# Vision selective state-space layer followed by a leaky-integrate-and-fire layer

A Trainium2 kernel in raw Bass, and a series of changes to it. Each change is traced through the code, then its result is given.

The kernel walks over images from `b = -1` to `B`, with images 1 to 6 in a `Fori` loop, and over `K` = 6 chunks of `T` = 384 pixels with 16 state steps each; loading the next image, preparing the next chunk, scanning, post-processing and the second layer overlap. The tensor engine fills four PSUM `work` banks in turn, and `filled` and `emptied` semaphores per bank order each fill against the engine that copies it out. The scalar engine copies banks and evaluates functions, the vector engine takes statistics and writes the residual into `img`, and the pool engine does clamps and scalings. The sync engine loads `xin` and stores the tile `ot`, whose reuse is ordered by `s_out`, raised by 16 for each store. `hold` adds an increment of a spare semaphore between a wait and the next instruction when `b` is a loop register.

## The inputs

The reference program's inputs, by name, type and shape:

~~~text
x: float32 [8, 48, 48, 256]
L0_conv_W_in: float32 [256, 1024]
L0_conv_conv_k: float32 [3, 3, 1, 512]
L0_conv_W_xproj: float32 [512, 40]
L0_conv_W_dt: float32 [8, 512]
L0_conv_b_dt: float32 [512]
L0_conv_A_log: float32 [16]
L0_conv_Dskip: float32 [512]
L0_conv_W_dtN: float32 [512, 16]
L0_conv_b_dtN: float32 [16]
L0_conv_ln_g: float32 [512]
L0_conv_ln_b: float32 [512]
L0_conv_W_out: float32 [512, 256]
L0_conv_b_out: float32 [256]
L1_conv_W: float32 [256, 256]
L1_conv_b: float32 [256]
~~~

## The kernel

This version passes the check below. Parts that the changes do not touch are left out, as marked.

~~~python
from contextlib import ExitStack
import concourse.bass as bass
from concourse import mybir
F32 = mybir.dt.float32
BF16 = mybir.dt.bfloat16
ALU = mybir.AluOpType
ACT = mybir.ActivationFunctionType
B, H, W, C = 8, 48, 48, 256
D, NS, RANK = 512, 16, 8
GROUP = 8
P = 128
CH, DC = C // P, D // P
ROWS = 8
T = ROWS * W
K = H // ROWS
NT = T // P
HW = H * W
HALO = (ROWS + 2) * W
WP = W + 2
TAPS = 9
LN_EPS = GN_EPS = 1e-5
EXP_CAP = float(2 ** 60)
PART_ROW = (0, 64, 96)
DT_ROW = 32
XP_ROWS = PART_ROW[2] + NS
NWORK = 4
NHT = 4
PRE, POST, L1, TIN, GN1 = "pre", "post", "l1", "tin", "gn1"
L1_CHUNKS = {1: (0, 1), 2: (2, 3), 3: (4, 5)}
TIN_CHUNKS = {2: (0, 1), 3: (2, 3), 4: (4, 5)}
CONV_PARTS = {2: [(0, 0, 7)], 3: [(0, 7, 9), (1, 0, 5)], 4: [(1, 5, 9), (2, 0, 3)],
# ... lines 32 to 86 left out
def bank_turns():
    turns, fills = {}, [0] * NWORK
    for b in range(-1, B + 1):
        for k in range(K):
            n = 0
            for s in range(NS):
                for kind, name in groups(k, s):
                    if kind in does(b, k):
                        turns[b, k, name] = (n % NWORK, fills[n % NWORK])
                        fills[n % NWORK] += 1
                    n += 1
    return turns
TURNS = bank_turns()
def turn(b, k, name):
    back = 0
    while k < 0:
        k, back = k + K, back + 1
    if isinstance(b, int):
        return TURNS.get((b - back, k, name))
    known = {i: TURNS[i - back, k, name] for i in range(1, B - 1) if (i - back, k, name) in TURNS}
    bank, last = known[B - 2]
    growth = last - known[B - 3][1]
    assert all(known[i] == (bank, last - (B - 2 - i) * growth) for i in known)
    assert last - (B - 3) * growth >= 0
    return bank, b * growth + (last - (B - 2) * growth)
def vssm_lif_kernel(nc, x, w_in, conv_k, w_xproj, w_dt, b_dt, a_log, dskip, w_dtn, b_dtn, ln_g, ln_b,
                    w_out, b_out, w1, b1, out):
    ctx = ExitStack()
    with ctx:
        def sb(name, shape, dt=F32):
            return ctx.enter_context(nc.sbuf_tensor(name, shape, dt))
        def sem(name):
            return ctx.enter_context(nc.semaphore(name))
# ... lines 120 to 181 left out
        work = ctx.enter_context(nc.psum_tensor("work", [P, NWORK, 512], F32))
        ht = ctx.enter_context(nc.psum_tensor("ht", [P, NHT, 512], F32))
# ... lines 184 to 202 left out
        s_dec = sem("decay_ready")
        s_u = sem("scan_input_ready")
        s_scan = sem("scans_done")
        s_ht = sem("states_transposed")
# ... lines 207 to 214 left out
        s_lif = sem("lif_steps")
        s_out = sem("out_tile_stored")
        s_edge = sem("xn_edge_zeroed")
        s_hold = {e: sem(f"{e}_wait_held") for e in ("pool", "act", "dve")}
        block = ctx.enter_context(nc.Block())
        def need(eng, s, value):
            if not isinstance(value, int) or value > 0:
                eng.wait_ge(s, value)
        def hold(name, eng, b):
            if not isinstance(b, int):
                eng.sem_inc(s_hold[name], 1)
        def await_filled(eng, b, k, name):
            at = turn(b, k, name)
            if at is not None:
                eng.wait_ge(filled[at[0]], at[1] + 1)
                return at[0]
        def await_emptied(eng, b, k, name):
            at = turn(b, k, name)
            if at is not None:
                eng.wait_ge(emptied[at[0]], at[1] + 1)
        def claim(pe, b, k, name):
            i, before = turn(b, k, name)
            need(pe, emptied[i], before)
            return i
        def img_par(b, d=0):
            return (b + d + 2) % 2
        def walk(eng, iteration):
            for k in range(2, K):
                iteration(-1, k)
            for k in range(K):
                iteration(0, k)
            with eng.Fori(1, B - 1, 1) as b:
                for k in range(K):
                    iteration(b, k)
            for k in range(K):
                iteration(B - 1, k)
            for k in range(4):
                iteration(B, k)
        x_v = x.rearrange("b (k r) w c -> b k (r w) c", r=ROWS)
        out_v = out.rearrange("b (k r) w c -> b k (r w) c", r=ROWS)
        @block.sync
        def _(sp):
            def load(dst, src):
                sp.dma_start(dst, src, allow_slow_non_contiguous=True).then_inc(s_w, 16)
            def load_x(b, kc, d):
                before = {0: 4 - K, 1: 2, 2: 2, 3: 3, 4: 3, 5: 4}[kc]
                await_filled(sp, b, before, f"ti{(kc - 1) % K}_1")
                sp.dma_start(xin[:, :, :], x_v[b + d, kc].rearrange("(m p) c -> p m c", p=P)).then_inc(s_xin, 16)
            load_x(-1, 0, 1)
            load(win[:, :, :], w_in.rearrange("(h p) n -> p h n", p=P))
            for c in range(DC):
                sp.dma_start(taps[:, c, :], conv_k.rearrange("i j o d -> d (i j o)")[c * P:(c + 1) * P, :],
                             allow_slow_non_contiguous=True).then_inc(s_w, 16)
            load(wx[:, :, :], w_xproj.rearrange("(c p) n -> p c n", p=P))
            load(wn[:, :, :], w_dtn.rearrange("(c p) n -> p c n", p=P))
            load(wo[:, :, :], w_out.rearrange("(c p) n -> p c n", p=P))
            for v, t in ((b_dt, bdt), (dskip, skip), (ln_g, gamma), (ln_b, beta), (b_out, bo), (b1, b1c)):
                load(t[:, :], v.rearrange("(c p) -> p c", p=P))
            load(a_raw[:, :], a_log.rearrange("(o n) -> o n", o=1).to_broadcast([P, NS]))
            sp.dma_start(w1s[:, :, :], w1.rearrange("(h p) n -> p h n", p=P)).then_inc(s_w1, 16)
            sp.wait_ge(s_set_pool, 1)
            load(wdt[DT_ROW:DT_ROW + RANK, :], w_dt)
            for r in PART_ROW:
                load(bn_rows[r:r + NS, :], b_dtn.rearrange("(n o) -> n o", o=1))
            def store(b, kc):
                await_emptied(sp, b, {0: 1, 1: 1, 2: 2, 3: 2, 4: 3, 5: 3}[kc], f"to{kc}_1")
                sp.dma_start(out_v[b - 1, kc].rearrange("(m p) c -> p m c", p=P),
                             ot[:, :, :]).then_inc(s_out, 16)
            def iteration(b, k):
                do = does(b, k)
                tin = TIN_CHUNKS.get(k, ()) if TIN in do else ()
                l1 = L1_CHUNKS.get(k, ()) if L1 in do else ()
                for n in range(2):
                    if tin and not (isinstance(b, int) and b == -1 and tin[n] == 0):
                        load_x(b, tin[n], 1)
                    if l1:
                        store(b, l1[n])
            walk(sp, iteration)
            sp.wait_ge(s_out, B * K * 16)
        N_W = (1 + DC + 3 + 6 + 1 + 1 + 3) * 16
        @block.gpsimd
        def _(pool):
            g = nc.gpsimd
            g.memset(wdt[:, :], 0.0)
            g.memset(wxp[:, :, :], 0.0)
            g.memset(wnp[:, :, :], 0.0)
            g.memset(one_hot[:, :], 0.0)
            g.memset(half_neg[:, :], -0.5)
            g.memset(xhp[:, :, :, :], 0.0)
            g.memset(volt[:, :, :], 0.0)
            g.memset(ident[:, :], 0.0)
# ... lines 306 to 320 left out
            for c in range(DC):
                g.tensor_scalar(skip_diag[:, c, :], ident[:, :], skip[:, c:c + 1], None, ALU.mult)
                for t in range(TAPS):
                    last = g.tensor_scalar(conv_diag[:, c, t, :], ident[:, :], taps[:, c, t:t + 1], None, ALU.mult)
            last.then_inc(s_set_pool, 1)
            def scale_input(w, e, b, k):
                await_emptied(pool, b, k, f"gv{w}")
                g.tensor_tensor(gn_rs[w][:, :], gn_ve[w][:, :], half_neg[:, 0:CH], ALU.pow).then_inc(s_gpl[w], 1)
                pool.wait_ge(s_gpl[w], e * 3 + 1)
                g.tensor_tensor(gn_mr[w][:, :], gn_mu[w][:, :], gn_rs[w][:, :], ALU.mult).then_inc(s_gpl[w], 1)
                pool.wait_ge(s_gpl[w], e * 3 + 2)
                hold("pool", pool, b)
                g.tensor_scalar(gn_nb[w][:, :], gn_mr[w][:, :], -1.0, 0.0, ALU.mult, ALU.add).then_inc(s_gpl[w], 1)
            def zero_edges(b, k):
                k1 = (k + 1) % K
                if k1 in (0, K - 1):
                    await_filled(pool, b, k - 1, f"z{DC - 1}")
                    hold("pool", pool, b)
                    edge = slice(0, W) if k1 == 0 else slice(HALO - W, HALO)
                    g.memset(xn[:, k1 % 3, :, edge], 0.0).then_inc(s_edge, 1)
            def scan_input(b, k, n, ahead):
                kq = (k + ahead) % K
                i = (b * K + k + ahead) * NS + n
                j = (kq * NS + n) % 3
                await_emptied(pool, b, k - 1 if n == 1 else k, f"bb{n}")
                need(pool, s_y, 3 * (i - 2))
                if n == 0:
                    await_emptied(pool, b, k, f"cv{DC - 1}")
                g.tensor_tensor(st[:, j, :, :], xc[:, kq % 2, :, :],
                                bbc[:, j, :].unsqueeze(1).to_broadcast([P, DC, T]),
                                ALU.mult).then_inc(s_u, 1)
            def split(b, k):
                q1 = b * K + k + 1
                kq = (k + 1) % K
                par = kq % 2
                await_emptied(pool, b, k, "dn")
                await_filled(pool, b, k - 1, f"bb{NS - 1}")
                _, r2, r3 = PART_ROW
                hold("pool", pool, b)
                g.tensor_copy(bparts[:, par, :], bprod[:, :]).then_inc(s_split, 1)
                pool.wait_ge(s_split, q1 * 5 + 1)
                g.tensor_tensor(bprod[r2:XP_ROWS, :], bprod[r2:XP_ROWS, :], bparts[r2:XP_ROWS, par, :],
                                ALU.subtract).then_inc(s_split, 1)
                pool.wait_ge(s_split, q1 * 5 + 2)
                hold("pool", pool, b)
                g.tensor_copy(bparts[r2:XP_ROWS, par, :], bprod[r2:XP_ROWS, :]).then_inc(s_split, 1)
                pool.wait_ge(s_split, q1 * 5 + 3)
                g.tensor_tensor(bprod[r3:XP_ROWS, :], bprod[r3:XP_ROWS, :], bparts[r3:XP_ROWS, par, :],
                                ALU.subtract).then_inc(s_split, 1)
                pool.wait_ge(s_split, q1 * 5 + 4)
                hold("pool", pool, b)
                g.tensor_copy(bparts[r3:XP_ROWS, par, :], bprod[r3:XP_ROWS, :]).then_inc(s_split, 1)
                pool.wait_ge(s_split, q1 * 5 + 5)
            def iteration(b, k):
                do = does(b, k)
                q0 = b * K + k - 1
                p0 = (k - 1) % 2
                for s in range(NS):
# ... lines 379 to 384 left out
                    if s == 1 and POST in do:
# ... lines 386 to 389 left out
                        pool.wait_ge(s_lnp, q0 * 6 + 2)
                        hold("pool", pool, b)
                        g.tensor_scalar(ln_nb[:, :], ln_mr[:, :], -1.0, 0.0, ALU.mult, ALU.add).then_inc(s_lnp, 1)
                    if s == 2 and POST in do:
                        pool.wait_ge(s_lnp, q0 * 6 + 3)
                        hold("pool", pool, b)
                        for m in range(NT):
                            g.tensor_scalar(y[:, p0, m, :], y[:, p0, m, :], ln_rs[:, m:m + 1], ln_nb[:, m:m + 1],
                                            ALU.mult, ALU.add).then_inc(s_lnp, 1)
                    if s == 9 and PRE in do:
                        pool.wait_ge(s_exp, b * K + k + 2)
                        dn = dt[:, (k + 1) % 2, :, :]
                        hold("pool", pool, b)
                        g.tensor_scalar(dn, dn, EXP_CAP, 0.0, ALU.min, ALU.max).then_inc(s_cap, 1)
                    if s == 13 and POST in do:
                        yg = y[:, p0, :, :].rearrange("p m d -> p (m d)").rearrange("p (c t) -> p c t", c=DC)
                        for c in range(DC):
                            await_emptied(pool, b, k, f"z{c}")
                            await_emptied(pool, b, k, f"bt{c}")
                            g.tensor_tensor(zs[:, c, :], zs[:, c, :], yg[:, c, :], ALU.mult).then_inc(s_yz, 1)
                    if s == 12 and PRE in do:
                        split(b, k)
                    if s == 15 and k == 4 and TIN in do:
                        scale_input(0, b + 1, b, k)
                    if s == 3 and k == 1 and GN1 in do:
                        await_filled(pool, b, 1 - K, "b1")
                        pool.wait_ge(s_setp, 1)
                        await_filled(pool, b, 3 - K, "l5_1")
                        scale_input(1, b - 1, b, k)
                        pool.wait_ge(s_gpl[1], (b - 1) * 3 + 3)
                        hold("pool", pool, b)
                        for h in range(CH):
                            last = g.tensor_scalar(w1s[:, h, :], w1t[:, h, :], gn_rs[1][:, h:h + 1], 0.0,
                                                   ALU.mult, ALU.add)
                        last.then_inc(s_w1s, 1)
            walk(pool, iteration)
        @block.scalar
        def _(act):
            a = nc.scalar
            TABLES = "natural_log_exp_and_others"
            a.preload_act_table_set(TABLES)
            act.wait_ge(s_w, N_W)
            a.activation(neg_a[:, :], a_raw[:, :], ACT.Exp).then_inc(s_set_act, 1)
            def iteration(b, k):
                do = does(b, k)
                q0, q1 = b * K + k - 1, b * K + k + 1
                k1 = (k + 1) % K
                p0, p1 = (k - 1) % 2, k1 % 2
                main, pre, post = "main" in do, PRE in do, POST in do
                def bank_copy(name, dst, cols, rows=P, view=lambda v: v, func=ACT.Copy, **kw):
                    i = await_filled(act, b, k, name)
                    if name[:2] == "ti":
                        hold("act", act, b)
                    a.activation(dst, view(work[0:rows, i, 0:cols]), func, **kw).then_inc(emptied[i], 1)
                for s in range(NS):
                    if s == 0 and pre:
                        d = 1 if k == K - 1 else 0
                        act.wait_ge(s_gpl[0], (b + d) * 3 + 3)
                        await_filled(act, b, k - 1, f"z{DC - 1}")
                        hold("act", act, b)
                        lo = k1 * T - W
                        r0, r1 = (W if k1 == 0 else 0), (HALO - W if k1 == K - 1 else HALO)
                        for h in range(CH):
                            last = a.activation(xn[:, k1 % 3, h, r0:r1], img[:, img_par(b, d), h, lo + r0:lo + r1],
                                                ACT.Identity, bias=gn_nb[0][:, h:h + 1], scale=gn_rs[0][:, h:h + 1])
                        last.then_inc(s_xn, 1)
                    if s == 9 and pre:
                        await_emptied(act, b, k, f"dt{DC - 1}")
                        a.activation(dt[:, p1, :, :], xb[:, :, :], ACT.Exp).then_inc(s_exp, 1)
                    if s == 10 and pre:
                        act.wait_ge(s_cap, q1 + 1)
                        a.activation(dt[:, p1, :, :], dt[:, p1, :, :], ACT.Ln, bias=1.0).then_inc(s_ln, 1)
                    for c, _, hi in CONV_PARTS.get(s, ()):
                        if hi == TAPS and pre:
                            if c == 0:
                                need(act, s_u, (q1 - 1) * NS)
                            bank_copy(f"cv{c}", xc[:, p1, c, :], T)
                    silu = False
                    for kind, name in groups(k, s):
                        if kind not in do:
                            continue
                        if name[:2] == "bb":
                            n = int(name[2:])
                            i = (q1 if n < 2 else q1 - 1) * NS + n
                            need(act, s_u, i - 2)
                            kq = k1 if n < 2 else k
                            bank_copy(name, bbc[:, (kq * NS + n) % 3, :], T)
                        elif name[:2] == "xh":
                            c = int(name[2:])
                            if c == 0:
                                await_filled(act, b, k - 1, "cv3")
                            if c == 1:
                                await_filled(act, b, k - 1, "cv1")
                            if c == 2:
                                await_filled(act, b, k - 1, "cv2")
                            if c == 3:
                                await_filled(act, b, k, "cv0")
                            bank_copy(name, xhp[:, c % 3, :, 1:1 + W], HALO,
                                          view=lambda v: v.rearrange("p (r w) -> p r w", w=W))
                        elif name[:2] == "cv":
                            continue
                        elif name == "xp":
                            await_emptied(act, b, k - 1, "dn")
                            bank_copy(name, xp[:, :], T, XP_ROWS)
                        elif name == "ct":
                            need(act, s_y, (q1 - 1) * NS * NT)
                            bank_copy(name, ct[:, p1, :], NT * NS)
                        elif name[:2] == "dt":
                            c = int(name[2:])
                            if c == 0:
                                await_filled(act, b, k - 1, "wo1")
                            bank_copy(name, xb[:, c, :], T, func=ACT.Identity, bias=bdt[:, c:c + 1])
                        elif name[:2] == "bt":
                            c = int(name[2:])
                            yg = y[:, p0, :, :].rearrange("p m d -> p (m d)").rearrange("p (c t) -> p c t", c=DC)
                            await_filled(act, b, k, f"bt{DC - 1}")
                            bank_copy(name, yg[:, c, :], T, func=ACT.Identity,
                                          bias=beta[:, c:c + 1], scale=gamma[:, c:c + 1])
                        elif name[0] == "z":
                            c = int(name[1:])
                            if c == 0:
                                if pre:
                                    act.wait_ge(s_dt, q1 + 1)
                                else:
                                    await_filled(act, b, k - 1, "wo1")
                            bank_copy(name, zs[:, c, :], T, func=ACT.Silu)
                            silu = True
                        elif name[:2] == "yi":
                            m = int(name[2:])
                            need(act, s_yz, (q1 - 1) * DC)
                            bank_copy(name, y[:, p1, m, :], D)
                        elif name[:2] == "ti":
                            kc, h = int(name[2]), int(name[4])
                            if not (isinstance(b, int) and b < 1):
                                act.wait_ge(s_lif, ((b - 1) * K + kc) * 6 + 6)
                            bank_copy(name, img[:, img_par(b, 1), h, kc * T:(kc + 1) * T], T)
                        elif name[:2] == "to":
                            kc, half = int(name[2]), int(name[4])
                            if half == 0:
                                need(act, s_out, ((b - 1) * K + kc) * 16)
                            dst = ot[:, 0:2, :] if half == 0 else ot[:, 2:3, :]
                            n = 2 if half == 0 else 1
                            bank_copy(name, dst, n * C, view=lambda v, n=n: v.rearrange("p (m c) -> p m c", m=n))
                    if silu:
                        a.preload_act_table_set(TABLES)
                    n = (s + 1) % NS
                    if (main if s < NS - 1 else pre):
                        ahead = 1 if s == NS - 1 else 0
                        qn = b * K + k + ahead
                        i = qn * NS + n
                        need(act, s_scan, i - 1)
                        if n == 0:
                            act.wait_ge(s_dt, qn + 1)
                            if isinstance(b, int) and b == -1:
                                act.wait_ge(s_set_dve, 3)
                        a.activation(decay[:, n % 2, :, :], dt[:, (k + ahead) % 2, :, :], ACT.Exp,
                                     scale=neg_a[:, n:n + 1]).then_inc(s_dec, 1)
            walk(act, iteration)
        @block.vector
        def _(dve):
# ... lines 550 to 553 left out
            for r in PART_ROW:
                v.tensor_copy(wxp[:, :, r:r + NS], wx[:, :, RANK:RANK + NS])
                v.tensor_copy(wnp[:, :, r:r + NS], wn[:, :, :])
                v.tensor_copy(one_hot[r:r + NS, :], ident[r:r + NS, r:r + NS])
            v.tensor_copy(wxp[:, :, DT_ROW:DT_ROW + RANK], wx[:, :, 0:RANK]).then_inc(s_set_dve, 1)
            dve.wait_ge(s_setp, 1)
            v.tensor_copy(w1t[:, :, :].rearrange("p h n -> p (h n)"), ht[:, 0, :]).then_inc(s_set_dve, 1)
            dve.wait_ge(s_set_act, 1)
            dve.wait_ge(s_set_dve, 2)
            v.tensor_scalar(neg_a[:, :], neg_a[:, :], -1.0, None, ALU.mult).then_inc(s_set_dve, 1)
            def channel_means(w, e):
                dve.wait_ge(s_gst[w], (e + 1) * CH * K)
                hold("dve", dve, e)
                for h in range(CH):
                    v.bn_aggr(gn_mv[w][:, h, :], gn_st[w][:, h, :]).then_inc(s_gag[w], 1)
            def group_deviation(w, e, b, k):
                i = await_filled(dve, b, k, f"gm{w}")
                v.tensor_copy(gn_mu[w][:, :], work[:, i, 0:CH]).then_inc(emptied[i], 1)
                await_emptied(dve, b, k, f"gm{w}")
                v.tensor_tensor(gn_dm[w][:, :], gn_mv[w][:, :, 0], gn_mu[w][:, :], ALU.subtract).then_inc(s_gdv[w], 1)
                dve.wait_ge(s_gdv[w], e * 3 + 1)
                v.tensor_tensor(gn_sq[w][:, :], gn_dm[w][:, :], gn_dm[w][:, :], ALU.mult).then_inc(s_gdv[w], 1)
                dve.wait_ge(s_gdv[w], e * 3 + 2)
                v.tensor_tensor(gn_dv[w][:, :], gn_sq[w][:, :], gn_mv[w][:, :, 1], ALU.add).then_inc(s_gdv[w], 1)
            def group_variance(w, b, k):
                i = await_filled(dve, b, k, f"gv{w}")
                v.tensor_scalar(gn_ve[w][:, :], work[:, i, 0:CH], GN_EPS, None, ALU.add).then_inc(emptied[i], 1)
# ... lines 581 to 618 left out
            def iteration(b, k):
                do = does(b, k)
                q0, q1 = b * K + k - 1, b * K + k + 1
                k1 = (k + 1) % K
                p0, p1 = (k - 1) % 2, k1 % 2
                main, pre, post = "main" in do, PRE in do, POST in do
                for s in range(NS):
                    i = (b * K + k) * NS + s
                    j = (k * NS + s) % 3
                    if main:
                        dve.wait_ge(s_dec, i + 1)
                        dve.wait_ge(s_u, i + 1)
                        if k > 0:
                            dve.wait_ge(s_carry, (b * (K - 1) + k - 1) * NS + s + 1)
# ... lines 633 to 638 left out
                        accumulate(b, k, s - 1, 0)
                    if s == 0 and post:
                        accumulate(b, k, NS - 1, 1)
                    if main and k < K - 1:
                        dve.wait_ge(s_scan, i + 1)
                        v.tensor_copy(carry[:, :, s], st[:, j, :, T - 1]).then_inc(s_carry, 1)
                    if s == 0 and post:
                        for m in range(NT):
                            dve.wait_ge(s_y, (q0 * NS + NS - 1) * 3 + m + 1)
                            v.bn_stats(ln_st[:, m, :], y[:, p0, m, :]).then_inc(s_lnst, 1)
                        for m in range(NT):
                            dve.wait_ge(s_lnst, q0 * NT + m + 1)
                            hold("dve", dve, b)
                            v.bn_aggr(ln_mv[:, m, :], ln_st[:, m, :]).then_inc(s_lnmv, 1)
                        dve.wait_ge(s_lnmv, q0 * NT + NT)
                        v.tensor_scalar(ln_ve[:, :], ln_mv[:, :, 1], LN_EPS, None, ALU.add).then_inc(s_lnve, 1)
                    if s == 11 and pre:
                        dve.wait_ge(s_ln, q1 + 1)
                        v.tensor_tensor(dt[:, p1, :, :], dt[:, p1, :, :], xb[:, :, :], ALU.max).then_inc(s_dt, 1)
                    if s == 12 and pre:
                        need(dve, s_split, q1 * 5)
                        jw = await_filled(dve, b, k, "dn")
                        v.scalar_tensor_tensor(out=bprod[:, :], in0=work[0:XP_ROWS, jw, 0:T], scalar=bn_rows[:, 0:1],
                                               in1=xp[:, :], op0=ALU.add, op1=ALU.mult).then_inc(emptied[jw], 1)
                    if s == 15 and post:
                        par = img_par(b, -1 if k == 0 else 0)
                        kc = (k - 1) % K
                        for h in range(CH):
                            jw = await_filled(dve, b, k, f"wo{h}")
                            xs = img[:, par, h, kc * T:(kc + 1) * T]
                            v.scalar_tensor_tensor(out=xs, in0=work[:, jw, 0:T], scalar=bo[:, h:h + 1],
                                                   in1=xs, op0=ALU.add, op1=ALU.add).then_inc(emptied[jw], 1)
                        for h in range(CH):
                            await_emptied(dve, b, k, f"wo{h}")
                            hold("dve", dve, b)
                            v.bn_stats(gn_st[1][:, h, kc * 6:kc * 6 + 6],
                                       img[:, par, h, kc * T:(kc + 1) * T]).then_inc(s_gst[1], 1)
                    if L1 in do and k in L1_CHUNKS:
                        if s == 9:
                            lif(b, k, L1_CHUNKS[k][0])
                        if s == 12:
                            lif(b, k, L1_CHUNKS[k][1])
                    if TIN in do and k in TIN_CHUNKS and s in (7, 13):
                        kc = TIN_CHUNKS[k][0 if s == 7 else 1]
                        for h in range(CH):
                            await_emptied(dve, b, k, f"ti{kc}_{h}")
                            hold("dve", dve, b)
                            v.bn_stats(gn_st[0][:, h, kc * 6:kc * 6 + 6],
                                       img[:, img_par(b, 1), h, kc * T:(kc + 1) * T]).then_inc(s_gst[0], 1)
                    if k == 4 and TIN in do:
                        if s == 13:
                            channel_means(0, b + 1)
                        if s == 14:
                            group_deviation(0, b + 1, b, k)
                        if s == 15:
                            group_variance(0, b, k)
                    if k == 1 and GN1 in do:
                        if s == 0:
                            channel_means(1, b - 1)
# ... lines 698 to 706 left out
        def _(pe):
            t = nc.tensor
            pe.wait_ge(s_w1, 16)
            pe.wait_ge(s_set_pool, 2)
            for hi in range(CH):
                for ho in range(CH):
                    last = t.transpose(ht[:, 0, hi * C + ho * P:hi * C + (ho + 1) * P],
                                       w1s[:, ho, hi * P:(hi + 1) * P], ident[:, :])
            last.then_inc(s_setp, 1)
            pe.wait_ge(s_set_dve, 2)
            pe.wait_ge(s_set_pool, 4)
            def conv(b, k, c, lo, hi):
                i = turn(b, k, f"cv{c}")[0]
                if lo == 0:
                    await_emptied(pe, b, k, f"xh{c}")
                    claim(pe, b, k, f"cv{c}")
                for tap in range(lo, hi):
                    dy, dx = divmod(tap, 3)
                    last = t.matmul(work[:, i, 0:T].rearrange("p (r w) -> p r w", w=W), conv_diag[:, c, tap, :],
                                    xhp[:, c % 3, dy:dy + ROWS, dx:dx + W], start=tap == 0, stop=tap == TAPS - 1)
                if hi == TAPS:
                    last.then_inc(filled[i], 1)
            def iteration(b, k):
                do = does(b, k)
                q0, q1 = b * K + k - 1, b * K + k + 1
                k1 = (k + 1) % K
                p0, p1 = (k - 1) % 2, k1 % 2
                main, pre = "main" in do, PRE in do
                xn0, xn1 = (k - 1) % 3, k1 % 3
                for s in range(NS):
                    for c, lo, hi in CONV_PARTS.get(s, ()):
                        if pre and lo > 0:
                            conv(b, k, c, lo, hi)
                    for kind, name in groups(k, s):
                        if kind not in do:
                            continue
                        if name[:2] == "cv":
                            for part in CONV_PARTS[s]:
                                if part[0] == int(name[2]):
                                    conv(b, k, *part)
                            continue
                        i = claim(pe, b, k, name)
                        if name[:2] == "bb":
                            n = int(name[2:])
                            par = p1 if n < 2 else k % 2
                            if n < 2:
                                pe.wait_ge(s_split, q1 * 5 + 5)
                            last = t.matmul(work[:, i, 0:T], one_hot[:, n:n + 1].to_broadcast([XP_ROWS, P]),
                                            bparts[:, par, :], start=True, stop=True)
                        elif name[:2] == "xh":
                            c = int(name[2:])
                            pe.wait_ge(s_xn, q1 + 1)
                            if c == 0 and k1 == 0:
                                pe.wait_ge(s_edge, (b + 1) * 2 + 1)
# ... lines 761 to 770 left out
                        elif name == "xp":
                            await_emptied(pe, b, k, f"cv{DC - 1}")
                            for c in range(DC):
                                last = t.matmul(work[0:XP_ROWS, i, 0:T], wxp[:, c, :], xc[:, p1, c, :],
                                                start=c == 0, stop=c == DC - 1)
                        elif name == "ct":
                            for m in range(NT):
                                for c in range(DC):
                                    last = t.matmul(work[:, i, m * NS:(m + 1) * NS], xc[:, p1, c, m * P:(m + 1) * P],
                                                    wx[:, c, RANK + NS:RANK + 2 * NS], start=c == 0, stop=c == DC - 1)
                        elif name[:2] == "dt":
# ... lines 782 to 784 left out
                        elif name == "dn":
                            pe.wait_ge(s_dt, q1 + 1)
                            for c in range(DC):
                                last = t.matmul(work[0:XP_ROWS, i, 0:T], wnp[:, c, :], dt[:, p1, c, :],
# ... lines 789 to 855 left out
_INS = ['x', 'L0_conv_W_in', 'L0_conv_conv_k', 'L0_conv_W_xproj', 'L0_conv_W_dt', 'L0_conv_b_dt', 'L0_conv_A_log',
        'L0_conv_Dskip', 'L0_conv_W_dtN', 'L0_conv_b_dtN', 'L0_conv_ln_g', 'L0_conv_ln_b', 'L0_conv_W_out',
        'L0_conv_b_out', 'L1_conv_W', 'L1_conv_b']
_OUTS = [((B, H, W, C), 'float32')]
def kernel(**inputs):
# ... lines 861 to 866 left out
    for name in _INS:
        a = _np.ascontiguousarray(inputs[name])
        arrays[f"in_{name}_dram"] = a
        args.append(nc.dram_tensor(f"in_{name}_dram", a.shape, _mybir.dt.from_np(a.dtype), kind="ExternalInput").ap())
    for i, (shape, dtype) in enumerate(_OUTS):
        dt = _mybir.dt.from_np(_np.dtype(dtype))
        args.append(nc.dram_tensor(f"out_{i}_dram", shape, dt, kind="ExternalOutput").ap())
# ... lines 874 to 878 left out
~~~

## The check

Each version is built for the chip and then run in the instruction-level simulator with its race detector on. The run must end, and the outputs must be finite and agree with the reference within bounds. A version can fail by a data race (a PSUM bank conflict among them), a semaphore race, a deadlock, NaN or inf, wrong values, a read of memory that it has not written, or a refusal by the build. The simulator fills memory that was never written with NaN and refuses most reads of bytes that still belong to an earlier tile.

## Change 1, to the kernel above

~~~diff
--- before.py
+++ after.py
@@ -563,7 +563,6 @@
             v.tensor_scalar(neg_a[:, :], neg_a[:, :], -1.0, None, ALU.mult).then_inc(s_set_dve, 1)
             def channel_means(w, e):
                 dve.wait_ge(s_gst[w], (e + 1) * CH * K)
-                hold("dve", dve, e)
                 for h in range(CH):
                     v.bn_aggr(gn_mv[w][:, h, :], gn_st[w][:, h, :]).then_inc(s_gag[w], 1)
             def group_deviation(w, e, b, k):
@@ -648,7 +647,6 @@
                             v.bn_stats(ln_st[:, m, :], y[:, p0, m, :]).then_inc(s_lnst, 1)
                         for m in range(NT):
                             dve.wait_ge(s_lnst, q0 * NT + m + 1)
-                            hold("dve", dve, b)
                             v.bn_aggr(ln_mv[:, m, :], ln_st[:, m, :]).then_inc(s_lnmv, 1)
                         dve.wait_ge(s_lnmv, q0 * NT + NT)
                         v.tensor_scalar(ln_ve[:, :], ln_mv[:, :, 1], LN_EPS, None, ALU.add).then_inc(s_lnve, 1)
@@ -670,7 +668,6 @@
                                                    in1=xs, op0=ALU.add, op1=ALU.add).then_inc(emptied[jw], 1)
                         for h in range(CH):
                             await_emptied(dve, b, k, f"wo{h}")
-                            hold("dve", dve, b)
                             v.bn_stats(gn_st[1][:, h, kc * 6:kc * 6 + 6],
                                        img[:, par, h, kc * T:(kc + 1) * T]).then_inc(s_gst[1], 1)
                     if L1 in do and k in L1_CHUNKS:
~~~

The change deletes three `hold("dve", dve, ...)` calls, before `bn_aggr` in `channel_means`, before `bn_aggr` on `ln_st`, and before `bn_stats` on `gn_st[1]`. Two things are to be checked: whether each register-valued wait inside the `Fori` loop can be built directly ahead of `bn_aggr` or `bn_stats`, and whether the waits on `s_gst`, `s_lnst` and `emptied` still order every read after its write.

Inside `Fori`, `b` is not an int, so `hold` there adds 1 to `s_hold["dve"]`; for the peeled images it emits nothing. The vector stream already has unheld register waits in the loop: `dve.wait_ge(s_y, (q0 * NS + NS - 1) * 3 + m + 1)` directly before `v.bn_stats(ln_st[:, m, :], ...)`, and `await_filled(dve, b, k, f"wo{h}")` directly before a `scalar_tensor_tensor` whose `xs` is indexed by `par`. `bn_aggr` has two operands with constant indices, which asks for no more than either, and the `bn_stats` on `gn_st[1]` has one operand indexed by `par` where that `scalar_tensor_tensor` has two. The three waits can be built.

`s_gst[w]` rises once per `bn_stats`, 2 halves times 6 chunks, so `(e + 1) * CH * K` = 12(e + 1) is reached with the last chunk of image `e`. `s_lnst` rises 3 times per chunk, and `q0 * NT + m + 1` includes tile `m`. `emptied` for `wo{h}` is raised by the `scalar_tensor_tensor` that writes the `img` slice read next. One wait covers two `bn_aggr` in `channel_means`; the vector queue is strict FIFO (Trainium skill, PSUM page), so the second cannot pass it. Every read stays behind its write.

Verdict: it passes the check.

Result: the version passed the check.

## Change 2, to the kernel above

~~~diff
--- before.py
+++ after.py
@@ -260,6 +260,7 @@
                 before = {0: 4 - K, 1: 2, 2: 2, 3: 3, 4: 3, 5: 4}[kc]
                 await_filled(sp, b, before, f"ti{(kc - 1) % K}_1")
                 sp.dma_start(xin[:, :, :], x_v[b + d, kc].rearrange("(m p) c -> p m c", p=P)).then_inc(s_xin, 16)
+            sp.sem_inc(s_out, 16)
             load_x(-1, 0, 1)
             load(win[:, :, :], w_in.rearrange("(h p) n -> p h n", p=P))
             for c in range(DC):
~~~

The change adds `sp.sem_inc(s_out, 16)` on the sync engine before the first `load_x`, and leaves every wait on `s_out` as it was. Two things are to be checked: whether the final `sp.wait_ge(s_out, B * K * 16)` covers the completion of every store, and whether the `need` on `s_out` keeps the `to{kc}_0` copy from writing `ot` before the previous store has read it.

`store` issues B * K = 48 DMAs that add 16 each, and the new `sp.sem_inc(s_out, 16)` adds 16 more, so the full count is 784. The final `sp.wait_ge(s_out, B * K * 16)` asks for 768, which 47 completed stores already give. The last store is no longer covered. This fault lies behind the whole `walk`.

The `need` before the `to{kc}_0` copy asks for 16n with n = (b - 1) * K + kc, a count that stood for n completed stores. At b = 1, kc = 1, still in k = 1 by `L1_CHUNKS`, it asks for 16. The `sem_inc` alone has supplied that, so the wait demands no store.

The scalar engine copies `to0_1`; the sync engine then issues `store(1, 0)`, which reads `ot[:, :, :]` and lifts `s_out` from 16 to 32 when it completes. The scalar engine's wait for `to1_0` passes at 16, and its copy writes `ot[:, 0:2, :]` with nothing ordering it behind that read. This is in the first image to be stored, so the data race on `ot` is met before the final wait.

Verdict: it fails with a data race.

Result: the version failed with a data race.

~~~text
RaceCondition: Single-core race (core 0)
WRITE(ot) without proper synchronization with prior op READ(ot) that updates out_tile_stored to 32, but this WRITE only waited on out_tile_stored >= 0. The prior op is SDMA packets on HWDGE queue of SP (qSPDynamicHW) engines 0,1,2,3,4,5,6,7,8,9,10,11,12,13,14,15 (#32 on engine 0).
Prior Instruction I-113 :  SP DMACopy out=[dt.float32@out_0_dram_set:R[SP_tmp_111][[256, 128], [32768, 3], [1, 256]], R64[SP_bcreg1_lo:SP_bcreg1_hi]] in=[dt.float32@ot_set:[[768, 128], [256, 3], [1, 256]], R64[SP_bcreg1_lo:SP_bcreg1_hi]] queue=qSPDynamicHW mode=Copy oob_is_err=True cce_op=AluOpType.bypass single_packet=False ant_dge_precooked=True  update:S[out_tile_stored]+=16
[cut]
~~~

## Change 3, to the kernel above

~~~diff
--- before.py
+++ after.py
@@ -260,6 +260,7 @@
                 before = {0: 4 - K, 1: 2, 2: 2, 3: 3, 4: 3, 5: 4}[kc]
                 await_filled(sp, b, before, f"ti{(kc - 1) % K}_1")
                 sp.dma_start(xin[:, :, :], x_v[b + d, kc].rearrange("(m p) c -> p m c", p=P)).then_inc(s_xin, 16)
+            sp.sem_inc(s_out, 16)
             load_x(-1, 0, 1)
             load(win[:, :, :], w_in.rearrange("(h p) n -> p h n", p=P))
             for c in range(DC):
@@ -290,7 +291,7 @@
                     if l1:
                         store(b, l1[n])
             walk(sp, iteration)
-            sp.wait_ge(s_out, B * K * 16)
+            sp.wait_ge(s_out, B * K * 16 + 16)
         N_W = (1 + DC + 3 + 6 + 1 + 1 + 3) * 16
         @block.gpsimd
         def _(pool):
@@ -526,7 +527,7 @@
                         elif name[:2] == "to":
                             kc, half = int(name[2]), int(name[4])
                             if half == 0:
-                                need(act, s_out, ((b - 1) * K + kc) * 16)
+                                act.wait_ge(s_out, ((b - 1) * K + kc) * 16 + 16)
                             dst = ot[:, 0:2, :] if half == 0 else ot[:, 2:3, :]
                             n = 2 if half == 0 else 1
                             bank_copy(name, dst, n * C, view=lambda v, n=n: v.rearrange("p (m c) -> p m c", m=n))
~~~

The change adds 16 to `s_out` on the sync engine at the start, and raises both the final wait and the wait before the `to{kc}_0` copy by 16. Two things are to be checked: whether `s_out` may take an increment from `sp.sem_inc` as well as from the stores, and whether each wait on `s_out` names the count at which the stores it needs have completed.

`sp.sem_inc(s_out, 16)` stands before `load_x(-1, 0, 1)`, ahead of every wait of the sync engine, which also issues every store. The Trainium skill's DMA page asks for a dedicated semaphore that is 0 at its first DMA use, and this one stands at 16; but it also describes a DMA's 16 as a sum of increments, complete when all the data has landed, and for these stores, issued by the sync engine, such a sum can be counted from 16 as well as from 0. After n completed stores `s_out` is therefore 16 + 16n, and the extra 16 is there without any help from the scalar engine.

The wait before `to{kc}_0` asks for 16n + 16, n = (b - 1) * K + kc. For n = 0 that is 16, met with no store, so no circle arises. For n > 0, store n cannot have been issued yet: it waits for `to{kc}_1`, copied after `to{kc}_0`, since the store reads all of `ot` on that one wait. With only n stores issued the count cannot exceed 16 + 16n, so reaching it means that all n have read `ot`.

The 48 stores bring the total to 48 * 16 + 16 = 784, and the final wait asks for `B * K * 16 + 16` = 784. Every store is covered.

Verdict: it passes the check.

Result: the version passed the check.

## Change 4, on top of change 1

~~~diff
--- before.py
+++ after.py
@@ -679,7 +679,6 @@
                         kc = TIN_CHUNKS[k][0 if s == 7 else 1]
                         for h in range(CH):
                             await_emptied(dve, b, k, f"ti{kc}_{h}")
-                            hold("dve", dve, b)
                             v.bn_stats(gn_st[0][:, h, kc * 6:kc * 6 + 6],
                                        img[:, img_par(b, 1), h, kc * T:(kc + 1) * T]).then_inc(s_gst[0], 1)
                     if k == 4 and TIN in do:
~~~

The change deletes the `hold("dve", dve, b)` call between the wait for `ti{kc}_{h}` to be emptied and the `bn_stats` that writes `gn_st[0]`. Two things are to be checked: whether the register-valued wait from `await_emptied` can be built directly ahead of a `bn_stats` whose `img` index also depends on `b`, and whether that `img` slice is completely written before `bn_stats` reads it.

`await_emptied` inside `Fori` waits for `at[1] + 1`, where `at[1]` is an expression in `b`, and the `img` operand is indexed by `img_par(b, 1)`. In the version it starts from, the vector stream already joins these two: `await_emptied(dve, b, k, f"wo{h}")` is followed directly by the `bn_stats` on `gn_st[1]`, which reads `img[:, par, h, ...]` with `par` from `img_par`. The `scalar_tensor_tensor` on `xs` behind `await_filled` has the same form. The wait and the `bn_stats` on `gn_st[0]` can be built side by side.

The slice `img[:, img_par(b, 1), h, kc * T:(kc + 1) * T]` is written by one scalar-engine `bank_copy` of `ti{kc}_{h}`, all 384 columns on 128 partitions, with `.then_inc(emptied[i], 1)` on the copy itself. `claim` lets a bank be refilled only after its `before` earlier fills are emptied, so `at[1] + 1` cannot be reached without this very copy. `bn_stats` names the same parity, `h` and `kc`. The deleted `hold` only raised `s_hold["dve"]`; the wait that orders the read stays, and the slice is whole when it is read.

Verdict: it passes the check.

Result: the version passed the check.
